# A change to a kernel

A Trainium2 kernel in raw Bass. Each change is traced through the code before it is run; then its result is given, and at the end why.

## The inputs

From the reference program:

~~~python
kernel_name = 'mk_decoder_preln_d1_seqx_r4_e7ee21'
~~~

The reference program's inputs, by name, type and shape:

~~~text
x: float32 [4, 1024, 256]
ctx_1024: float32 [4, 77, 256]
mask_BxSxS2_ik0: int32 [4, 1024, 77]
L0_attn_qkv_w: float32 [768, 256]
L0_attn_qkv_b: float32 [768]
L0_attn_out_w: float32 [256, 256]
L0_attn_out_b: float32 [256]
L0_xattn_Wq: float32 [256, 256]
L0_xattn_bq: float32 [256]
L0_xattn_Wk: float32 [256, 256]
L0_xattn_bk: float32 [256]
L0_xattn_Wv: float32 [256, 256]
L0_xattn_bv: float32 [256]
L0_xattn_Wo: float32 [256, 256]
L0_xattn_bo: float32 [256]
L0_ffn_index_b: int32 [512]
L0_ffn_index_t: int32 [512]
L0_ffn_sw1: float32 [128, 256]
L0_ffn_sb1: float32 [128]
L0_ffn_sw2: float32 [128, 256]
L0_ffn_sb2: float32 [128]
L0_ffn_sw3: float32 [256, 128]
L0_ffn_sb3: float32 [256]
L0_ffn_s_ln_g: float32 [128]
L0_ffn_s_ln_b: float32 [128]
L0_ffn_sg_w: float32 [1, 256]
L0_ffn_sg_b: float32 [1]
L0_ffn_eg_w: float32 [8, 256]
L0_ffn_eg_b: float32 [8]
L0_ffn_exp_bias: float32 [8]
L0_ffn_ew1: float32 [8, 128, 256]
L0_ffn_eb1: float32 [8, 128]
L0_ffn_ew2: float32 [8, 128, 256]
L0_ffn_eb2: float32 [8, 128]
L0_ffn_ew3: float32 [8, 256, 128]
L0_ffn_eb3: float32 [8, 256]
L0_ffn_sel_ln_g: float32 [128]
L0_ffn_sel_ln_b: float32 [128]
~~~

## The kernel

This version passes the check below. Parts that the changes do not touch are left out, as marked.

~~~python
from collections import namedtuple
from contextlib import ExitStack
import concourse.bass as bass
from concourse import mybir
F32 = mybir.dt.float32
BF16 = mybir.dt.bfloat16
I32 = mybir.dt.int32
U32 = mybir.dt.uint32
ALU = mybir.AluOpType
ACT = mybir.ActivationFunctionType
P = 128
NB, S, D = 4, 1024, 256
TPB = S // P
NT = NB * TPB
CH = D // P
NH, HD = 16, 16
HC = NH // CH
HV = HD + 1
RG = 4
KX = 77
HF = 128
NE = 8
MT = 512 // P
EPS = 1e-6
LN_EPS = 1e-5
FAR = 3e38
LOW = 1e30
XSCALE = 1.0 / 16.0
GT = 4
NG = NT // GT
GW = GT * P
# ... lines 32 to 37 stand in the diff
UB = 3
NMG = -(-NBLK // UB)
UNITS = (tuple(("F", g) for g in range(6)) + (("G", 0),) + tuple(("F", g) for g in range(6, NG - 1))
         + (("F", NG - 1),) + tuple(("M", k) for k in range(NMG)))
NU = len(UNITS)
AT = {u: n for n, u in enumerate(UNITS)}
GATHERED = AT[("G", 0)]
FIRST_M = AT[("M", 0)]
BIAS_ROWS = 64 + NE
# ... lines 47 to 49 left out
def wait(eng, sem, value):
    if value > 0:
        eng.wait_ge(sem, value)
def decoder_block(nc, A):
    ctx = ExitStack()
    with ctx:
        def sb(name, shape, dt=F32):
            return ctx.enter_context(nc.sbuf_tensor(name, shape, dt))
        def sem(name):
            return ctx.enter_context(nc.semaphore(name))
# ... lines 60 to 65 stand in the diff
        iota8 = sb("iota8", [P, NE])
# ... lines 67 to 89 left out
        y_bias = sb("y_bias", [P, D])
# ... lines 91 to 97 stand in the diff
        w_gate = sb("w_gate", [P, CH, NE + 1])
# ... lines 99 to 105 left out
        xmask = sb("xmask", [P, NT, KX], I32)
        xbias = sb("xbias", [P, 2, GT, KX])
# ... lines 108 to 115 left out
        neg_many = sb("neg_many", [P, AHEAD + 1])
# ... lines 117 to 121 left out
        h1t = sb("h1t", [P, 3, CH, GW])
# ... lines 123 to 135 stand in the diff
        sc = sb("sc", [P, 2, KX])
# ... lines 137 to 139 left out
        psum_ = sb("psum_", [P, 2])
        rsum = sb("rsum", [P, 2])
        prob_t = sb("prob_t", [KX, 2, P])
        def kt(slot, ch):
            return arena[:, slot, ch * GW:(ch + 1) * GW]
        def qall(slot, ch):
            return arena[:, slot, (CH + ch) * GW:(CH + ch + 1) * GW]
# ... lines 147 to 149 left out
        def qpair(slot, ch):
            k = 2 * CH + 2 * ch
            return arena[:, slot, k * GW:(k + 2) * GW].rearrange("p (s n) -> p s n", s=2)
        def ksum(slot, ch):
            return arena[:, 2, (CH * slot + ch) * GW:(CH * slot + ch + 1) * GW]
        def qkc(slot, ch):
            k = 2 * CH + CH * slot + ch
# ... lines 157 to 159 left out
                                  for n in range(4))
# ... lines 161 to 167 stand in the diff
        th = in_s[:, 512:1024]
        z_t = in_s[:, 1024:2048].rearrange("p (s n) -> p s n", s=2)
# ... lines 170 to 182 left out
        we_odd = [w_flat[:, 0:we_size], w_flat[:, we_size:2 * we_size], vp_flat[:, 0:we_size],
                  vp_flat[:, we_size:2 * we_size], rden_t[:, :, :].rearrange("p j d -> p (j d)")[:, 0:we_size],
# ... lines 185 to 187 left out
        token_u = sb("token_u", [P, NBLK], U32)
        ones16 = sb("ones16", [P, P], BF16)
        causal16 = sb("causal16", [P, P], BF16)
# ... lines 191 to 197 stand in the diff
        place = sb("place", [P, MT, NE])
# ... lines 199 to 208 stand in the diff
        m_r = sb("m_r", [P, NMG, GT])
# ... lines 210 to 231 left out
        pair_r = sb("pair_r", [P, MT])
# ... lines 233 to 239 stand in the diff
            sem(f"{n}_in") for n in ("b_qkv", "w_xk", "w_xq", "w_xo", "w_ffn", "w_moe"))
        w_qk_in = sem("w_qk_in")
        x_first = [sem(f"x_first{h}") for h in range(2)]
        x_in = [None] + [sem(f"x_in{g}") for g in range(1, NG)]
        rden_in = [sem(f"rden_in{j}") for j in range(GT)]
        mask_in = [sem(f"mask_in{g}") for g in range(2)]
        rows_stored = [sem(f"rows_stored{g}") for g in range(NG)]
        out_stored = sem("out_stored")
        (t1_done, qk_done, v_done, s_done, ktr_done, st_done, t2_done, sc_done, num_done, den_done, ptr_done,
         out_done, px_done, prep_pe, t3_done, x1_done, x12_done, ztr_done, y_done) = (
            sem(f"pe_{n}") for n in ("t1", "qk", "v", "s", "ktr", "st", "t2", "xscore", "num", "den", "ptr",
# ... lines 251 to 255 left out
        (x1_ready, x2_ready, stat_done, mv_ready, s_masked, qk_ready, qkc_ready, ksum_ready, state_ready,
         v_ready, max_done, nmx_ready, attn_ready, den_ready, rden_ready, rsum_done, xmask_ready, prep_dve,
         init_dve, first_stat, mv_first_ready, u_ready, z_ready, zstat_done, zmv_ready, out_ready) = (
            sem(f"dve_{n}") for n in ("x1", "x2", "stat", "mv", "s_masked", "qk", "qkc", "ksum", "state",
# ... lines 260 to 288 left out
        rows = A["rows"].rearrange("n (a d) -> (n a) d", a=2)[0:NT * P, :]
        rows_v = rows.rearrange("(t p) d -> t p d", p=P)
        rows_2 = A["rows"].rearrange("n (a d) -> (n a) d", a=2)
        hs_v = rows_2[NT * P:(NT + NBLK) * P, :].rearrange("(b p) d -> p b d", p=P)
        to_hs = rows_2[0:(NT + NBLK) * P, :]
        n_base = NB * S * 2 * D // BW
        to_base = A["rows"].rearrange("n d -> (n d)")[0:n_base * BW].rearrange("(n d) -> n d", d=BW)
        base_v = to_base[BASE_AT:BASE_AT + NBLK * P, :].rearrange("(b p) d -> p b d", p=P)
# ... lines 297 to 302 stand in the diff
            return 0 <= t < NT
        def odd_of(k):
            return [b for b in blocks_of(k) if 2 * b + 1 < NHALF]
        def blocks_of(k):
            return range(UB * k, min(UB * k + UB, NBLK))
# ... lines 308 to 315 left out
        def part_bank(n, lo):
            return 3 if lo else 0
        later_odd = [b for k in range(1, NMG) for b in odd_of(k)]
        def ahead(n, k):
            return sum(u[0] == k for u in UNITS[:n])
# ... lines 321 to 329 stand in the diff
        def parts(n):
            return ((0, size(n)),)
        def v_place(t):
# ... lines 333 to 340 stand in the diff
                sp.dma_start(dst, src).then_inc(done, 16)
# ... lines 342 to 350 left out
            for n in (1, 0, 2):
                part = slice(n * D, (n + 1) * D)
# ... lines 353 to 432 left out
        def _(pe):
            def transpose(dst, src):
                return pe.transpose(dst, src, ident[:, :])
            def tr_h1(t, dst):
                wait(pe, h1_ready, t + 1)
                for ch in range(CH):
                    mm = transpose(dst[:, ch * P:(ch + 1) * P], h1[:, t % 2, ch * P:(ch + 1) * P])
                mm.then_inc(t1_done, 1)
            def qk_block(g, blk, dst):
                wait(pe, h1t_ready, GT * (g + 1))
# ... lines 443 to 447 left out
            def values(t):
                wait(pe, h1t_ready, t + 1)
                for ch in range(CH):
                    mm = pe.matmul(v_place(t), h1t[:, (t // GT) % 3, ch, tok(t)], w_qkv[:, ch, 2 * D:3 * D],
                                   start=(ch == 0), stop=(ch == CH - 1))
                mm.then_inc(v_done, 1)
            def scores(t):
# ... lines 455 to 505 stand in the diff
                if is_tile(B):
# ... lines 507 to 510 left out
                    mm.then_inc(t2_done, 1)
# ... lines 512 to 518 stand in the diff
                    mm.then_inc(ktr_done, 1)
                if g < NG:
                    wait(pe, x1_ready, i - 1)
# ... lines 522 to 532 stand in the diff
                    for ch in range(CH):
# ... lines 534 to 570 stand in the diff
                    wait(pe, exp_done, B + 1)
# ... lines 572 to 574 left out
                if is_tile(M):
                    wait(pe, attn_ready, M + 1)
                    wait(pe, qk_ready, min(4 * NG, 4 * g + i % GT + 1))
                    if i == NT - 1:
                        pe.wait_ge(prep_dve, 6)
                    for ch in range(CH):
                        mm = pe.matmul(bank[0][:, 0:D], attn_t[:, M % 2, ch, :], w_out[:, ch, :],
                                       start=(ch == 0), stop=(ch == CH - 1))
# ... lines 583 to 592 stand in the diff
# ... lines 593 to 624 left out
            def centre_w3(pe):
                pe.wait_ge(prep_dve, 3)
                pe.matmul(bank[0][:, 0:D], lnb_wide[:, :], w_3[:, :], start=True, stop=False, skip_group_check=True)
                pe.matmul(bank[0][:, D:2 * D], mean128[:, :], w_3c[:, :], start=False, stop=True,
                          skip_group_check=True).then_inc(prep_pe, 1)
# ... lines 630 to 654 left out
            def gate_products(pe, n, half, expert=None, load_expert=None):
                if not 0 <= n < NU:
                    return
                if half == 0:
                    wait(pe, h3t_ready, 2 * (n + 1))
                    wait(pe, th_ready, dense(n))
                    wait(pe, z_ready, dense(n))
                    wait(pe, mz_ready, 2 * ahead(n, "M"))
                if is_dense(n):
                    for ch in range(CH):
                        mm = pe.matmul(sbank[2 + half][:, :], w_12[:, ch, half * HF:(half + 1) * HF], h3t[:, n % 2, ch, :],
                                       start=(ch == 0), stop=(ch == CH - 1))
                        if ch == CH - 1:
                            mm.then_inc((x1_done, x12_done)[half], 1)
                        if load_expert and half:
                            load_expert()
                else:
                    k = UNITS[n][1]
                    own = rows_of(n, half)
                    if half == 0:
                        pe.wait_ge(we_odd_in[min(k, 1)], 16 * 2 * (len(odd_of(0)) if k == 0 else len(later_odd)))
                    for j in range(own.start, own.stop):
                        b = UB * k + j
                        dst = sbank[2 + half][:, (j - own.start) * D:(j - own.start + 1) * D]
                        for ch in range(CH):
                            w = (we_12[:, bass.ds(expert[b], 1), ch, :].rearrange("p o n -> p (o n)"),
                                 we_odd[b][:, 2 * ch * HF:2 * (ch + 1) * HF])
                            for o in range(2):
                                at = slice(j * P + o * HB, j * P + (o + 1) * HB)
                                pe.matmul(dst[o * HB:(o + 1) * HB, :], h3t[:, n % 2, ch, at], w[o], start=(ch == 0),
                                          stop=False, skip_group_check=True)
                        for o in range(2):
                            hot = block_hot[:, 2 * b + o:2 * b + o + 1].to_broadcast([BIAS_ROWS, HB])
                            mm = pe.matmul(dst[o * HB:(o + 1) * HB, :], hot, be_16[:, 0:2 * HF],
                                           start=False, stop=True, skip_group_check=True)
                        if j + 1 < size(n):
                            load_expert()
                    mm.then_inc((mxa_done, x12_done)[half], 1)
                    if half == 1:
                        load_expert()
# ... lines 695 to 712 left out
            def y_products(pe, n, expert=None, load_expert=None):
# ... lines 714 to 723 left out
                for j in range(size(n)):
# ... lines 725 to 729 left out
                    else:
# ... lines 731 to 734 left out
                        for o in range(2):
                            at = slice(j * P + o * HB, j * P + (o + 1) * HB)
                            pe.matmul(dst[o * HB:(o + 1) * HB, :], z_t[:, n % 2, at], w[o], start=True, stop=False,
                                      skip_group_check=True)
# ... lines 739 to 755 left out
            def route_ranks(pe):
# ... lines 757 to 761 left out
                for m in range(MT - 1):
                    later = onehot16[:, m:m + 1, :].to_broadcast([P, MT - 1 - m, NE])
                    pe.matmul(bank[3][:, (m + 1) * NE:MT * NE], ones16[:, :], later, start=False, stop=False,
                              skip_group_check=True)
# ... lines 766 to 826 left out
        def _(act):
            def copy(dst, src):
                return act.activation(dst, src, ACT.Copy)
            def flat(t):
                return t.rearrange("p c n -> p (c n)")
# ... lines 832 to 835 left out
            def evict_h1(t, src):
                wait(act, t1_done, t + 1)
                copy(h1t[:, (t // GT) % 3, :, tok(t)], src[:, 0:D].rearrange("p (c n) -> p c n", c=CH))\
                    .then_inc(h1t_ready, 1)
            def parities(g, ch):
                for par in range(2):
                    wait(act, qk_ready, 4 * g + 3 + ch)
                    wait(act, s_done, GT * (g - 1))
                    act.activation(qpar(g % 2, ch, par), qall(g % 2, ch), ACT.Identity, scale=parity[:, par:par + 1])\
                        .then_inc(qpar_ready, 1)
            def step(act, i):
# ... lines 847 to 856 stand in the diff
                    copy(flat(h2t[:, B % 2]), bank[1][:, 0:D]).then_inc(h2t_ready, 1)
                if i > NT:
                    gates(i - NT - 1, 0)
                if is_tile(F):
                    if i == 0:
                        act.wait_ge(first_chain, 16)
                        norm_h1(F, nr_first[:, AHEAD:AHEAD + 1], r_first[:, AHEAD:AHEAD + 1])
                    else:
                        wait(act, nr_ready, i)
# ... lines 866 to 872 stand in the diff
                if is_tile(F):
                    evict_h1(F, bank[3])
                if g < NG and blk >= 2:
                    parities(g, blk - 2)
                if is_tile(B):
                    wait(act, nmx_ready, B + 1)
                    wait(act, ptr_done, B - 1)
                    wait(act, rsum_done, B - 1)
                    act.activation(prob[:, B % 2, :], sc[:, B % 2, :], ACT.Exp, bias=nmx[:, B % 2:B % 2 + 1], scale=XSCALE,
                                   accum_out=psum_[:, B % 2:B % 2 + 1]).then_inc(exp_done, 1)
                if is_tile(B):
                    wait(act, ptr_done, B + 1)
                    wait(act, px_done, B - 1)
                    copy(prob_t[:, B % 2, :], bank[1][0:KX, 0:P]).then_inc(pt_ready, 1)
# ... lines 887 to 897 left out
            def norm_h3(n):
                if kind(n) != "F":
                    return
                G = UNITS[n][1]
# ... lines 902 to 922 left out
            def gates(n, half):
# ... lines 924 to 932 left out
                elif is_moe(n):
                    k = UNITS[n][1]
                    own = rows_of(n, half)
# ... lines 936 to 1000 left out
        def _(dve):
            def heads(t):
                return t.rearrange("p (a s e) -> p a s e", s=2, e=HD)
            def qk_evict(n, src):
                g, blk = n // 4, n % 4
                wait(dve, qk_done, n + 1)
                wait(dve, s_done, GT * (g - 1))
                wait(dve, num_done, GT * (g - 2))
                cb = BLOCKS[blk]
                dst = kt(g % 2, blk) if blk < 2 else qall(g % 2, blk - 2)
                dve.tensor_scalar(dst, src[:, :], b_qk[:, cb:cb + 1], EPS, ALU.add, ALU.max).then_inc(qk_ready, 1)
            def v_evict(t):
                wait(dve, v_done, t + 1)
                wait(dve, num_done, t - 2)
                v_of = vp[:, t % 3].rearrange("p a (q e) -> p a q e", q=4)[:, :, 0:4:3, :]
                dve.tensor_tensor(v_of, heads(v_place(t)), heads(b_v[:, :]), ALU.add).then_inc(v_ready, 1)
            def sum_keys(g, ch):
# ... lines 1018 to 1021 left out
                dve.tensor_tensor_scan(ksum(g % 2, ch), kt(g % 2, ch), zero1[:, 0:1].to_broadcast([P, GW]), before,
                                       ALU.add, ALU.add).then_inc(ksum_ready, 1)
            def by_queries(g, ch):
                wait(dve, qk_ready, 4 * g + 3 + ch)
# ... lines 1026 to 1059 stand in the diff
                    dve.tensor_tensor(x[:, X1, :], bank[0][:, 0:D], x[:, X1, :], ALU.add).then_inc(x1_ready, 1)
# ... lines 1061 to 1065 left out
                if is_tile(X2):
                    norms.append((2, X2))
                    wait(dve, px_done, X2 + 1)
                    wait(dve, rsum_done, X2 + 1)
                    dve.scalar_tensor_tensor(out=x[:, X2, :], in0=bank[3][:, 0:D], scalar=rsum[:, X2 % 2:X2 % 2 + 1],
                                             in1=x[:, X2, :], op0=ALU.mult, op1=ALU.add).then_inc(x2_ready, 1)
                if i > NT:
                    z_variance(i - NT - 3)
                for k, t in norms:
# ... lines 1075 to 1078 left out
                    else:
                        wait(dve, x2_ready, t + 1)
# ... lines 1081 to 1084 left out
                if norms:
                    wait(dve, stat_done, i + 1)
                    for k, t in norms:
                        last = dve.bn_aggr(mv[:, i, k, :], stats[:, k, :])
# ... lines 1089 to 1105 stand in the diff
                    wait(dve, exp_done, B - 1)
                    dve.wait_ge(xbias_ready, B // GT + 1)
                    dve.tensor_tensor_reduce(sc[:, B % 2, :], bank[1][:, 0:KX], xbias[:, (B // GT) % 2, B % GT, :], 1.0, -LOW,
                                             ALU.add, ALU.max, mx[:, B % 2:B % 2 + 1]).then_inc(max_done, 1)
                if is_tile(B):
                    wait(dve, max_done, B + 1)
                    dve.tensor_scalar(nmx[:, B % 2:B % 2 + 1], mx[:, B % 2:B % 2 + 1], -XSCALE, None, ALU.mult)\
# ... lines 1113 to 1141 stand in the diff
                    if i == NT + 1:
# ... lines 1143 to 1145 left out
            def prep(dve):
                dve.wait_ge(w_ffn_in, 16 * 7)
                dve.tensor_copy(lnb_wide[:, :], ln_b[:, 0:1].to_broadcast([P, P])).then_inc(prep_dve, 1)
# ... lines 1149 to 1187 left out
            def gated(n):
# ... lines 1189 to 1198 left out
                elif is_moe(n):
                    k = UNITS[n][1]
                    for half in range(2):
                        own = rows_of(n, half)
# ... lines 1203 to 1250 left out
            def split_biases(part):
# ... lines 1252 to 1262 left out
                if part == 3:
                    rows = slice(0, BIAS_ROWS)
# ... lines 1265 to 1325 left out
            def block_rows():
                rows = slice(0, BIAS_ROWS)
# ... lines 1328 to 1363 left out
            dve.tensor_copy(bq_wide[:, :, :], b_xqkv[:, 0, :].unsqueeze(2).to_broadcast([P, CH, P])).then_inc(prep_dve, 1)
            for t in range(GT):
                dve.wait_ge(t1_done, t + 1)
                dve.tensor_copy(h1t[:, 0, :, tok(t)], bank[2 + t % 2][:, 0:D].rearrange("p (c n) -> p c n", c=CH))\
                    .then_inc(h1t_ready, 1)
            dve.wait_ge(b_qkv_in, 16 * 3)
            dve.tensor_scalar(b_qk[:, :], b_qk[:, :], EPS, None, ALU.add).then_inc(init_dve, 1)
            first_stats_of(GT, AHEAD)
            dve.wait_ge(init_dve, 1)
# ... lines 1373 to 1380 left out
            first_stats_of(AHEAD, AHEAD + 1)
            dve.wait_ge(consts_in, 16 * 6)
            dve.wait_ge(ident_xv_in, 16 * 2)
            dve.tensor_copy(ident16[:, :], ident[:, :]).then_inc(init_dve, 1)
            dve.memset(to_heads[:, :, :], 0.0).then_inc(init_dve, 1)
            dve.wait_ge(init_dve, 3)
# ... lines 1387 to 1394 stand in the diff
            z_variance(1)
# ... lines 1396 to 1426 left out
        def _(pool):
            first_chain_at = {0: 0, 2: 4, GT: 8, AHEAD: 12}
            def chain_first(lo, hi):
                n = hi - lo
                k = first_chain_at[lo]
                pool.wait_ge(mv_first_ready, hi)
# ... lines 1433 to 1437 left out
                pool.tensor_tensor(r_first[:, lo:hi], ve_first[:, lo:hi], neg_many[:, 0:n], ALU.pow)\
                    .then_inc(first_chain, 1)
                pool.wait_ge(first_chain, k + 3)
                pool.tensor_tensor(nr_first[:, lo:hi], nm_first[:, lo:hi], r_first[:, lo:hi], ALU.mult)\
# ... lines 1442 to 1462 stand in the diff
                    pool.tensor_scalar(ve[:, i, :], mv[:, i, :, 1], LN_EPS, 1.0, ALU.add, ALU.mult).then_inc(ve_ready, 1)
# ... lines 1464 to 1473 left out
                if is_tile(K):
                    wait(pool, h1_ready, K + 1)
                    pool.tensor_tensor(x[:, K, :], x[:, K, :], b_out[:, :], ALU.add).then_inc(x_biased, 1)
                if i % GT == 0 and i // GT < NG:
                    G = i // GT
                    if G == 0:
                        pool.wait_ge(prep_act, 7)
                    wait(pool, xmask_ready, G + 1)
                    off = (GT * G // TPB) * KX
                    pool.tensor_tensor(xbias[:, G % 2, :, :], xbias[:, G % 2, :, :],
                                       c_score[:, off:off + KX].unsqueeze(1).to_broadcast([P, GT, KX]), ALU.add)\
                        .then_inc(xbias_ready, 1)
            def norm_h3(n):
                if kind(n) != "F":
                    return
                G = UNITS[n][1]
# ... lines 1490 to 1499 left out
            def bias_tiles(n):
                if kind(n) == "F":
                    G = UNITS[n][1]
# ... lines 1503 to 1530 left out
            def at(q):
# ... lines 1532 to 1627 left out
def kernel(**inputs):
# ... lines 1629 to 1634 left out
    both = lambda n, axis=1: np.concatenate([a[n + "1"], a[n + "2"]], axis=axis)
# ... lines 1636 to 1673 left out
    A = {k: nc.dram_tensor(f"in_{k}", v.shape, mybir.dt.from_np(v.dtype), kind="ExternalInput").ap()
         for k, v in arrays.items()}
    A["rows"] = nc.dram_tensor("rows", (NB * S, 2 * D), F32, kind="Internal").ap()
    A["out"] = nc.dram_tensor("out_0", (NB * S, D), F32, kind="ExternalOutput").ap()
# ... lines 1678 to 1680 left out
~~~

## The check

Each version is built for the chip and then run in the instruction-level simulator with its race detector on. The run must end, and the outputs must be finite and agree with the reference within bounds. A version can fail by a data race, a semaphore race, a deadlock, NaN or inf, wrong values, a read of memory that it has not written, or a refusal by the build. The simulator fills memory that was never written with NaN and refuses most reads of bytes that still belong to an earlier tile.

## Change 1, to the kernel above

~~~diff
--- before.py
+++ after.py
@@ -32,6 +32,8 @@
 AHEAD = 8
 BLOCKS = (2, 3, 0, 1)
 NS = NT + 5
+CK = P // 2
+NOM = slice(D, D + P)
 HB = P // 2
 NHALF = 2 * MT + NE - 1
 NBLK = -(-NHALF // 2)
@@ -60,6 +62,7 @@
         ident = sb("ident", [P, P])
         ident16 = sb("ident16", [P, P], BF16)
         causal = sb("causal", [P, P])
+        causal_ck = sb("causal_ck", [P, CK])
         own_wide = sb("own_wide", [P, HC * HV])
         to_heads = sb("to_heads", [P, CH, 32])
         parity = sb("parity", [P, 2])
@@ -91,7 +94,6 @@
         we_12 = sb("we_12", [P, NE, CH, 2 * HF])
         we_3 = sb("we_3", [P, NE, D])
         be = sb("be", [BIAS_ROWS, 2 * HF + D])
-        be_rest = sb("be_rest", [BIAS_ROWS, 2 * HF + D])
         be_mid = sb("be_mid", [BIAS_ROWS, 2 * HF + D], BF16)
         be_16 = sb("be_16", [BIAS_ROWS, 2 * HF + D], BF16)
         own_expert = sb("own_expert", [BIAS_ROWS, NE])
@@ -123,13 +125,18 @@
         arena = sb("arena", [P, 3, 4 * CH * GW])
         vp = sb("vp", [P, 3, NH // 2, 2 * 2 * HD])
         k_tok = sb("k_tok", [P, 2, D])
-        state = sb("state", [P, 3, CH, 2, HD])
-        state_wide = sb("state_wide", [P, 2, CH, RG, 2 * HD])
-        own_pair = sb("own_pair", [P, RG])
+        state = sb("state", [P, 3, 2, CH, 2 * HD])
+        state_wide = sb("state_wide", [P, 2, 2, CH, RG, 2 * HD])
+        own_block = sb("own_block", [P, RG, 2 * HD])
+        late = state_wide[:, :, :, :, :, :].rearrange("p s k c r e -> p (s k c r e)")
+        be_rest = late[0:BIAS_ROWS, 0:2 * HF + D]
+        over = late[:, 512:512 + NE * 2 * MT].rearrange("p (e k) -> p e k", e=NE)
+        past = late[:, 576:576 + 2 * NBLK * NE].rearrange("p (b e) -> p b e", e=NE)
+        block_oh = late[0:BIAS_ROWS, 704:704 + 2 * NBLK * NE].rearrange("p (b e) -> p b e", e=NE)
         den = sb("den", [P, P])
         rden = sb("rden", [P, P])
         rden_t = sb("rden_t", [P, GT, D])
-        s_t = sb("s_t", [P, RG, 4, P])
+        s_t = sb("s_t", [P, 2, RG, 4, CK])
         attn_t = sb("attn_t", [P, 2, CH, P])
         h2 = sb("h2", [P, 2, D])
         h2t = sb("h2t", [P, 2, CH, P])
@@ -161,7 +168,7 @@
         ctx_t, xk_t, xv_t = (prep_[:, 4 * CH * D + n * CH * NB * KX:4 * CH * D + (n + 1) * CH * NB * KX]
                              .rearrange("p (c n) -> p c n", c=CH) for n in range(3))
         in_h = h1t[:, :, :, :].rearrange("p s c n -> p (s c n)")
-        in_s = s_t[:, :, :, :].rearrange("p r a n -> p (r a n)")
+        in_s = s_t[:, :, :, :, :].rearrange("p s r a n -> p (s r a n)")
         h3 = in_h[:, 0:1024].rearrange("p (j d) -> p j d", j=GT)
         h3t = in_h[:, 1024:3072].rearrange("p (s c n) -> p s c n", s=2, c=CH)
         hx = in_s[:, 0:512]
@@ -191,7 +198,6 @@
         one1 = sb("one1", [P, 1])
         iota16 = sb("iota16", [P, 2 * NBLK])
         iota64 = sb("iota64", [P, 2 * MT])
-        over = sb("over", [P, NE, 2 * MT])
         blocks = sb("blocks", [P, NE])
         end_block = sb("end_block", [P, NE])
         base = sb("base", [P, NE])
@@ -199,10 +205,8 @@
         slot_f = sb("slot_f", [P, MT])
         slot_u = sb("slot_u", [P, MT], U32)
         slot_y = sb("slot_y", [P, MT], U32)
-        past = sb("past", [P, 2 * NBLK, NE])
         block_e = sb("block_e", [P, 2 * NBLK])
         block_i = sb("block_i", [P, 2 * NBLK], I32)
-        block_oh = sb("block_oh", [BIAS_ROWS, 2 * NBLK, NE])
         block_sum = sb("block_sum", [BIAS_ROWS, 2 * NBLK])
         block_hot = sb("block_hot", [BIAS_ROWS, 2 * NBLK], BF16)
         m_ve = sb("m_ve", [P, GT])
@@ -233,7 +237,8 @@
         mix = sb("mix", [P, MT, 2])
         g_zstats = sb("g_zstats", [P, MT, 6])
         g_zmv = sb("g_zmv", [P, MT, 2])
-        sbank = [ctx.enter_context(nc.psum_tensor(f"sbank{i}", [P, 512], F32)) for i in range(RG)]
+        sall = ctx.enter_context(nc.psum_tensor("sbank", [P, RG, 512], F32))
+        sbank = [sall[:, r, :] for r in range(RG)]
         bank = [ctx.enter_context(nc.psum_tensor(f"bank{i}", [P, 512], F32)) for i in range(4)]
         ident_xv_in, consts_in, ones_set = sem("ident_xv_in"), sem("consts_in"), sem("ones_set")
         b_qkv_in, w_xk_in, w_xq_in, w_xo_in, w_ffn_in, w_moe_in = (
@@ -297,6 +302,11 @@
         block = ctx.enter_context(nc.Block())
         def tok(t):
             return slice((t % GT) * P, (t % GT + 1) * P)
+        def part(t, c):
+            first = (t % GT) * P + c * CK
+            return slice(first, first + CK)
+        def chunk(c):
+            return slice(c * CK, (c + 1) * CK)
         def starts(t):
             return t % TPB == 0
         def is_tile(t):
@@ -321,9 +331,9 @@
         def dense(n):
             return ahead(n, "F") + ahead(n, "G")
         def on_dve(t):
-            return 2 * t + (t == NT)
+            return t + (t == NT)
         def on_act(t):
-            return 2 * t - (t == NT)
+            return t - (t == NT)
         def rows_of(n, half):
             first = (size(n) + 1) // 2
             return slice(first * half, size(n) if half else first)
@@ -333,8 +343,10 @@
             return bank[2][:, D:2 * D] if t else bank[0][:, 0:D]
         def rows_ahead(n):
             return sum(size(u) for u in range(n))
-        def updates(t):
-            return t - t // TPB
+        def states(t):
+            return 2 * t - t // TPB
+        def sums_of(c):
+            return sbank[2 + c][:, D + P:D + P + CH * 2 * HD]
         @block.sync
         def _(sp):
             def load(dst, src, done):
@@ -455,51 +467,69 @@
                 slot = (t // GT) % 2
                 wait(pe, qk_ready, 4 * (t // GT) + 2)
                 wait(pe, qpar_ready, 4 * (t // GT + 1))
-                wait(pe, s_masked, 2 * t)
-                wait(pe, s_copied, 2 * t)
+                wait(pe, s_masked, t)
+                wait(pe, s_copied, t)
+                wait(pe, attn_ready, t)
+                wait(pe, state_ready, states(t + 1))
                 for ch in range(CH):
-                    for r in range(RG):
-                        rows = slice(32 * r, 32 * r + 32)
-                        both = sbank[r][:, 2 * ch * P:2 * (ch + 1) * P].rearrange("p (s n) -> p s n", s=2)
-                        mm = pe.matmul(both, kt(slot, ch)[rows, tok(t)], qpair(slot, ch)[rows, :, tok(t)],
-                                       start=True, stop=True)
+                    for c in range(2):
+                        for r in range(RG):
+                            rows = slice(32 * r, 32 * r + 32)
+                            both = sbank[r][chunk(c), 2 * ch * CK:2 * (ch + 1) * CK].rearrange("p (s n) -> p s n", s=2)
+                            mm = pe.matmul(both, kt(slot, ch)[rows, part(t, c)], qpair(slot, ch)[rows, :, part(t, c)],
+                                           start=True, stop=True)
                 mm.then_inc(s_done, 1)
             def denominators(g):
                 wait(pe, qkc_ready, 2 * g + 2)
                 wait(pe, den_ready, g)
-                wait(pe, ktok_ready, GT * g + 1)
-                wait(pe, v_ready, GT * g + 2)
+                wait(pe, h1t_ready, min(GT * g + AHEAD + 1, NT))
+                wait(pe, x2_ready, GT * g - 3)
                 for ch in range(CH):
                     for j in range(GT):
-                        mm = pe.matmul(bank[2][32 * j:32 * j + 32, D:D + P], to_heads[:, ch, :],
+                        mm = pe.matmul(bank[3][32 * j:32 * j + 32, D:D + P], to_heads[:, ch, :],
                                        qkc(g % 2, ch)[:, tok(j)], start=(ch == 0), stop=(ch == CH - 1),
                                        skip_group_check=True)
                 mm.then_inc(den_done, 1)
             def from_state(t):
                 slot = (t // GT) % 2
-                wait(pe, h1t_ready, min(t + 1 + AHEAD + 1, NT))
-                wait(pe, x2_ready, t - 2)
-                wait(pe, wide_ready, updates(t))
-                for ch in range(CH):
-                    pe.matmul(bank[3][:, ch * P:(ch + 1) * P],
-                              state_wide[:, (t - 1) % 2, ch, :, :].rearrange("p r e -> p (r e)"),
-                              qall(slot, ch)[:, tok(t)], start=(ch == 0), stop=False, skip_group_check=True)
+                wait(pe, s_copied, on_act(t + 1))
+                wait(pe, s_masked, on_dve(t + (t == NT - 1)))
+                wait(pe, wide_ready, t + 1)
+                for c in range(1 if starts(t) else 0, 2):
+                    for ch in range(CH):
+                        for r in range(RG):
+                            at = D + ch * CK
+                            pe.matmul(sbank[2 + c][32 * r:32 * r + 32, at:at + CK], state_wide[:, t % 2, c, ch, r, :],
+                                      qall(slot, ch)[:, part(t, c)], start=(ch == 0), stop=False, skip_group_check=True)
             def numerators(t):
-                wait(pe, h1t_ready, min(t + 1 + AHEAD + 1, NT))
-                wait(pe, x2_ready, t - 2)
                 first = starts(t)
                 wait(pe, s_masked, on_dve(t + 1))
                 wait(pe, s_pooled, on_act(t + 1))
                 wait(pe, v_ready, t + 1)
                 for ch in range(CH):
                     for par in range(2):
+                        for c in range(2):
+                            for r in range(RG):
+                                head = HC * ch + 2 * r + par
+                                at = D + ch * CK
+                                v_of = vp[chunk(c), t % 3, head // 2, 32 * par:32 * par + 32]
+                                mm = pe.matmul(sbank[2 + c][32 * r:32 * r + 32, at:at + CK], v_of,
+                                               s_t[chunk(c), t % 2, r, 2 * ch + par, :],
+                                               start=(first and c + ch + par == 0),
+                                               stop=(ch + par == 2), skip_group_check=True)
+                mm.then_inc(num_done, 1)
+            def key_values(t):
+                wait(pe, ktok_ready, t + 1)
+                wait(pe, v_ready, t + 1)
+                wait(pe, s_copied, on_act(t))
+                for ch in range(CH):
+                    for c in range(2 if (t + 1) % TPB else 1):
                         for r in range(RG):
-                            head = HC * ch + 2 * r + par
-                            v_of = vp[:, t % 3, head // 2, 32 * par:32 * par + 32]
-                            mm = pe.matmul(bank[3][32 * r:32 * r + 32, ch * P:(ch + 1) * P], v_of,
-                                           s_t[:, r, 2 * ch + par, :], start=(first and ch + par == 0),
-                                           stop=(ch + par == 2), skip_group_check=True)
-                mm.then_inc(num_done, 1)
+                            v_of = vp[chunk(c), t % 3, RG * ch + r, :].rearrange("p (q e) -> p q e", q=4)[:, 0:4:3, :]
+                            mm = pe.matmul(sums_of(c)[32 * r:32 * r + 32, ch * 2 * HD:(ch + 1) * 2 * HD],
+                                           k_tok[chunk(c), t % 2, ch * P + 32 * r:ch * P + 32 * r + 32], v_of,
+                                           start=True, stop=True, skip_group_check=True)
+                mm.then_inc(st_done, 1)
             def step(pe, i):
                 K, M, B, F, V = i, i - 1, i - 3, i + AHEAD, i + 1
                 g = i // GT + 1
@@ -512,7 +542,6 @@
                 if is_tile(K):
                     wait(pe, qk_ready, 4 * (K // GT) + 2)
                     wait(pe, ktok_ready, K)
-                    wait(pe, den_ready, -(-K // GT))
                     wait(pe, v_ready, K + 1)
                     for ch in range(CH):
                         mm = transpose(bank[2][:, ch * P:(ch + 1) * P], kt((K // GT) % 2, ch)[:, tok(K)])
@@ -522,11 +551,6 @@
                     qk_block(g, i % GT, bank[0])
                 if i > NT:
                     gate_products(pe, i - NT - 1, 0)
-                if is_tile(F):
-                    wait(pe, x2_ready, i - 3)
-                    wait(pe, attn_ready, M)
-                    wait(pe, state_ready, 2 * updates(K))
-                    tr_h1(F, bank[3])
                 if is_tile(B):
                     wait(pe, h2t_ready, B + 1)
                     off = (B // TPB) * KX
@@ -534,37 +558,28 @@
                         mm = pe.matmul(bank[1][:, 0:KX], h2t[:, B % 2, ch, :], w_score[:, ch, off:off + KX],
                                        start=(ch == 0), stop=(ch == CH - 1))
                     mm.then_inc(sc_done, 1)
-                if is_tile(V):
-                    wait(pe, ktok_ready, K + 1)
-                    values(V)
-                if i > NT:
-                    gate_products(pe, i - NT - 1, 1)
-                if is_tile(M) and not starts(M):
-                    from_state(M)
                 if i == NT - 1:
                     wait(pe, x1_ready, i - 1)
                     wait(pe, qk_ready, 4 * NG)
                     centre_w3(pe)
                 if is_tile(M):
+                    from_state(M)
                     numerators(M)
-                if is_tile(K) and (K + 1) % TPB:
-                    wait(pe, ktok_ready, K + 1)
-                    wait(pe, x2_ready, i - 3)
-                    wait(pe, h1t_ready, min(i + AHEAD + 1, NT))
-                    wait(pe, v_ready, K + 1)
-                    for ch in range(CH):
-                        for r in range(RG):
-                            col = D + ch * 2 * HD
-                            v_of = vp[:, K % 3, RG * ch + r, :].rearrange("p (q e) -> p q e", q=4)[:, 0:4:3, :]
-                            mm = pe.matmul(bank[3][32 * r:32 * r + 32, col:col + 2 * HD],
-                                           k_tok[:, K % 2, ch * P + 32 * r:ch * P + 32 * r + 32], v_of,
-                                           start=True, stop=True, skip_group_check=True)
-                    mm.then_inc(st_done, 1)
-                if is_tile(K) and K % GT == 0:
-                    denominators(K // GT)
                 if i == 0:
                     pe.wait_ge(prep_act, 7)
                     pe.wait_ge(prep_dve, 5)
+                if is_tile(K):
+                    key_values(K)
+                if i > NT:
+                    gate_products(pe, i - NT - 1, 1)
+                if is_tile(F):
+                    wait(pe, x2_ready, i - 3)
+                    tr_h1(F, bank[3])
+                if is_tile(V):
+                    wait(pe, ktok_ready, K + 1)
+                    values(V)
+                if is_tile(K) and K % GT == 0:
+                    denominators(K // GT)
                 if is_tile(K):
                     scores(K)
                 if is_tile(B):
@@ -583,10 +598,10 @@
                     mm.then_inc(out_done, 1)
                 if is_tile(B):
                     wait(pe, pt_ready, B + 1)
-                    if is_tile(M):
-                        wait(pe, attn_ready, M + 1)
+                    wait(pe, x2_ready, B)
+                    wait(pe, h1t_ready, min(i + AHEAD + 1, NT))
                     if is_tile(K):
-                        wait(pe, state_ready, 2 * updates(K + 1))
+                        wait(pe, den_ready, K // GT + 1)
                     pe.matmul(bank[3][:, 0:D], prob_t[:, B % 2, :], w_value[0:KX, B // TPB, :], start=True, stop=True)\
                         .then_inc(px_done, 1)
                 if i >= NT:
@@ -847,10 +862,11 @@
                 K, M, B, F = i, i - 1, i - 3, i + AHEAD
                 g, blk = i // GT + 1, i % GT
                 if is_tile(M):
-                    for r in range(on_act(M + 1) - on_act(M)):
+                    if on_act(M + 1) > on_act(M):
                         wait(act, s_done, M + 1)
-                        wait(act, num_done, M)
-                        copy(flat(s_t[:, r, :, :]), sbank[r][:, :]).then_inc(s_copied, 1)
+                        wait(act, num_done, M - 1)
+                        copy(s_t[:, M % 2, 2:RG, :, :].rearrange("p r a n -> p r (a n)"), sall[:, 2:RG, 0:4 * CK])\
+                            .then_inc(s_copied, 1)
                 if is_tile(B):
                     wait(act, t2_done, B + 1)
                     wait(act, sc_done, B - 1)
@@ -866,7 +882,7 @@
                         norm_h1(F, nr[:, i - 1, 0:1], rr[:, i - 1, 0:1])
                 if is_tile(K):
                     wait(act, ktr_done, K + 1)
-                    wait(act, st_done, updates(K - 1))
+                    wait(act, st_done, K - 1)
                     copy(k_tok[:, K % 2, :], bank[2][:, 0:D]).then_inc(ktok_ready, 1)
                 if i == NT - 1:
                     norm_h3(0)
@@ -1026,34 +1042,35 @@
                 wait(dve, ksum_ready, 2 * g + ch + 1)
                 wait(dve, den_done, g - 1)
                 dve.tensor_tensor(qkc(g % 2, ch), ksum(g % 2, ch), qall(g % 2, ch), ALU.mult).then_inc(qkc_ready, 1)
-            def new_state(t):
-                u = updates(t)
-                wait(dve, st_done, u + 1)
-                wait(dve, wide_ready, updates(t - 2))
-                wait(dve, state_ready, 2 * u)
-                added = bank[3][:, D:D + CH * 2 * HD].rearrange("p (c s e) -> p c s e", c=CH, s=2)
-                for par in range(2):
-                    own = parity[:, par:par + 1]
-                    now = state[:, t % 3, :, par, :]
-                    if starts(t):
-                        dve.tensor_scalar(now, added[:, :, par, :], own, None, ALU.mult).then_inc(state_ready, 1)
-                    else:
-                        dve.scalar_tensor_tensor(out=now, in0=added[:, :, par, :], scalar=own,
-                                                 in1=state[:, (t - 1) % 3, :, par, :], op0=ALU.mult, op1=ALU.add)\
-                            .then_inc(state_ready, 1)
-            def mask_scores(t, lo=0, hi=RG):
-                own = range(on_act(t + 1) - on_act(t), RG)
-                for r in own[lo:hi]:
-                    wait(dve, s_done, t + 1)
-                    wait(dve, num_done, t)
-                    dve.tensor_tensor(s_t[:, r, :, :], sbank[r][:, :].rearrange("p (s q) -> p s q", s=4),
-                                      causal[:, :].unsqueeze(1).to_broadcast([P, 4, P]), ALU.mult)\
-                        .then_inc(s_masked, 1)
+            def inner_state(t):
+                wait(dve, st_done, t + 1)
+                wait(dve, wide_ready, t - 1)
+                wait(dve, state_ready, states(t))
+                now = state[:, t % 3, 1, :, :].rearrange("p c e -> p (c e)")
+                if starts(t):
+                    dve.tensor_copy(now, sums_of(0)).then_inc(state_ready, 1)
+                else:
+                    dve.tensor_tensor(now, sums_of(0), state[:, t % 3, 0, :, :].rearrange("p c e -> p (c e)"), ALU.add)\
+                        .then_inc(state_ready, 1)
+            def next_state(t):
+                wait(dve, state_ready, states(t) + 1)
+                wait(dve, wide_ready, t - 1)
+                dve.tensor_tensor(state[:, (t + 1) % 3, 0, :, :].rearrange("p c e -> p (c e)"), sums_of(1),
+                                  state[:, t % 3, 1, :, :].rearrange("p c e -> p (c e)"), ALU.add).then_inc(state_ready, 1)
+            def mask_scores(t, r):
+                wait(dve, s_done, t + 1)
+                wait(dve, num_done, t - 1)
+                dve.tensor_tensor(s_t[:, t % 2, r:r + 2, :, :],
+                                  sall[:, r:r + 2, 0:4 * CK].rearrange("p r (a n) -> p r a n", a=4),
+                                  causal_ck[:, :].unsqueeze(1).unsqueeze(1).to_broadcast([P, 2, 4, CK]), ALU.mult)\
+                    .then_inc(s_masked, 1)
             def step(dve, i):
                 K, M, X1, B, X2, V, L = i, i - 1, i - 2, i - 3, i - 4, i + 1, i + AHEAD + 1
                 g = i // GT + 1
                 if is_tile(M):
-                    mask_scores(M, 0, 1 if i < NT else RG)
+                    mask_scores(M, 0)
+                    if i == NT:
+                        mask_scores(M, 2)
                 if is_tile(X1):
                     wait(dve, out_done, X1 + 1)
                     wait(dve, x_biased, X1 + 1)
@@ -1089,17 +1106,6 @@
                     last.then_inc(mv_ready, 1)
                 if g < NG:
                     qk_evict(4 * g + i % GT, bank[0])
-                if is_tile(M) and i < NT:
-                    mask_scores(M, 1)
-                if is_tile(V):
-                    v_evict(V)
-                if i % GT == 0 and i // GT < NG:
-                    G = i // GT
-                    wait(dve, xbias_ready, G - 1)
-                    wait(dve, max_done, GT * (G - 1))
-                    dve.wait_ge(mask_in[GT * G // (NT // 2)], 16)
-                    dve.tensor_scalar(xbias[:, G % 2, :, :], xmask[:, GT * G:GT * (G + 1), :], 0, -FAR,
-                                      ALU.is_equal, ALU.mult).then_inc(xmask_ready, 1)
                 if is_tile(B):
                     dve.wait_ge(init_pool, 1)
                     dve.wait_ge(sc_done, B + 1)
@@ -1113,29 +1119,42 @@
                         .then_inc(nmx_ready, 1)
                 if i == NT - 1:
                     centre_w3()
+                if is_tile(M):
+                    wait(dve, num_done, M + 1)
+                    dve.wait_ge(rden_in[M % GT], 16 * CH * (M // GT + 1))
+                    if is_tile(K):
+                        wait(dve, st_done, K + 1)
+                    wait(dve, out_done, M - 1)
+                    dve.tensor_tensor(attn_t[:, M % 2, :, :].rearrange("p c (k n) -> p k c n", k=2),
+                                      sall[:, 2:RG, NOM].rearrange("p k (c n) -> p k c n", c=CH),
+                                      rden_t[:, M % GT, :].rearrange("p (c k n) -> p k c n", c=CH, k=2), ALU.mult)\
+                        .then_inc(attn_ready, 1)
+                if is_tile(K):
+                    inner_state(K)
+                if is_tile(B):
+                    wait(dve, exp_done, B + 1)
+                    dve.reciprocal(rsum[:, B % 2:B % 2 + 1], psum_[:, B % 2:B % 2 + 1]).then_inc(rsum_done, 1)
+                if is_tile(K) and (K + 1) % TPB:
+                    next_state(K)
+                if i % GT == 0 and i // GT < NG:
+                    G = i // GT
+                    wait(dve, xbias_ready, G - 1)
+                    wait(dve, max_done, GT * (G - 1))
+                    dve.wait_ge(mask_in[GT * G // (NT // 2)], 16)
+                    dve.tensor_scalar(xbias[:, G % 2, :, :], xmask[:, GT * G:GT * (G + 1), :], 0, -FAR,
+                                      ALU.is_equal, ALU.mult).then_inc(xmask_ready, 1)
                 if g < NG:
                     if i % GT in (1, 2):
                         sum_keys(g, i % GT - 1)
                     if i % GT == 3:
                         by_queries(g, 0)
-                if is_tile(M):
-                    wait(dve, num_done, M + 1)
-                    dve.wait_ge(rden_in[M % GT], 16 * CH * (M // GT + 1))
-                    if is_tile(K):
-                        wait(dve, st_done, updates(K + 1))
-                    wait(dve, out_done, M - 1)
-                    dve.tensor_tensor(attn_t[:, M % 2, :, :].rearrange("p c n -> p (c n)"), bank[3][:, 0:D],
-                                      rden_t[:, M % GT, :], ALU.mult).then_inc(attn_ready, 1)
-                if is_tile(K) and (K + 1) % TPB:
-                    new_state(K)
-                if is_tile(B):
-                    wait(dve, exp_done, B + 1)
-                    dve.reciprocal(rsum[:, B % 2:B % 2 + 1], psum_[:, B % 2:B % 2 + 1]).then_inc(rsum_done, 1)
+                if is_tile(V):
+                    v_evict(V)
                 if g < NG and i % GT == 3:
                     by_queries(g, 1)
                 if is_tile(K) and K % GT == 0:
                     wait(dve, den_done, K // GT + 1)
-                    dve.tensor_scalar(den[:, :], bank[2][:, D:D + P], EPS, None, ALU.max).then_inc(den_ready, 1)
+                    dve.tensor_scalar(den[:, :], bank[3][:, D:D + P], EPS, None, ALU.max).then_inc(den_ready, 1)
                     dve.wait_ge(den_ready, K // GT + 1)
                     dve.reciprocal(rden[:, :], den[:, :]).then_inc(rden_ready, 1)
                 if i >= NT:
@@ -1387,8 +1406,11 @@
             own = own_wide[:, :].rearrange("p (h v) -> p h v", h=HC)[:, :, HD]
             for ch in range(CH):
                 dve.tensor_copy(to_heads[:, ch, HC * ch:HC * (ch + 1)], own).then_inc(init_dve, 1)
-            pairs = own_wide[:, :].rearrange("p (r s v) -> p r s v", r=RG, s=2)[:, :, :, HD]
-            dve.tensor_tensor(own_pair[:, :], pairs[:, :, 0], pairs[:, :, 1], ALU.add).then_inc(init_dve, 1)
+            dve.tensor_copy(own_block[:, :, :].rearrange("p r (s e) -> p (r s) e", s=2),
+                            own_wide[:, :].rearrange("p (h v) -> p h v", h=HC)[:, :, 0:HD]).then_inc(init_dve, 1)
+            for c in range(2):
+                dve.tensor_copy(causal_ck[chunk(c), :], causal[chunk(c), chunk(c)]).then_inc(init_dve, 1)
+            dve.wait_ge(init_dve, 8)
             prep(dve)
             for i in range(NT + 4):
                 step(dve, i)
@@ -1442,21 +1464,22 @@
                     .then_inc(first_chain, 1)
             def step(pool, i):
                 K, M, X1, X2, L = i, i - 1, i - 2, i - 4, i + AHEAD + 1
-                if is_tile(M) and (M + 1) % TPB:
+                if is_tile(M):
                     if M == 0:
-                        pool.wait_ge(init_dve, 6)
-                    wait(pool, state_ready, 2 * updates(M + 1))
-                    wait(pool, num_done, M)
-                    pool.tensor_tensor(state_wide[:, M % 2, :, :, :],
-                                       state[:, M % 3, :, :, :].rearrange("p c s e -> p c (s e)").unsqueeze(2)
-                                       .to_broadcast([P, CH, RG, 2 * HD]),
-                                       own_pair[:, :].unsqueeze(1).unsqueeze(3).to_broadcast([P, CH, RG, 2 * HD]),
+                        pool.wait_ge(init_dve, 8)
+                    c = 1 if starts(M) else 0
+                    n = (2 - c) * CH
+                    wait(pool, state_ready, states(M) + 1)
+                    wait(pool, num_done, M - 1)
+                    pool.tensor_tensor(state_wide[:, M % 2, c:2, :, :, :].rearrange("p k c r e -> p (k c) r e"),
+                                       state[:, M % 3, c:2, :, :].rearrange("p k c e -> p (k c) e").unsqueeze(2)
+                                       .to_broadcast([P, n, RG, 2 * HD]),
+                                       own_block[:, :, :].unsqueeze(1).to_broadcast([P, n, RG, 2 * HD]),
                                        ALU.mult).then_inc(wide_ready, 1)
-                if is_tile(M):
-                    for r in range(on_act(M + 1) - on_act(M)):
-                        wait(pool, s_copied, 2 * M + r + 1)
-                        pool.tensor_tensor(s_t[:, r, :, :], s_t[:, r, :, :],
-                                           causal[:, :].unsqueeze(1).to_broadcast([P, 4, P]), ALU.mult)\
+                    if on_act(M + 1) > on_act(M):
+                        wait(pool, s_copied, M + 1)
+                        scored = s_t[:, M % 2, 2:RG, :, :].rearrange("p r a n -> p (r a) n")
+                        pool.tensor_tensor(scored, scored, causal_ck[:, :].unsqueeze(1).to_broadcast([P, 8, CK]), ALU.mult)\
                             .then_inc(s_pooled, 1)
                 if is_tile(X1) or is_tile(L) or is_tile(X2):
                     wait(pool, mv_ready, i + 1)
~~~

### Trace

1. The diff in order.
   - Constants: CK=64 and NOM=256:384.
   - SBUF: `causal_ck` and `own_block` are new. `state` and `state_wide` get a half-tile axis. `be_rest`, `over`, `past` and `block_oh` become views of `state_wide`. `s_t` gets two slots.
   - PSUM: the four score banks become one tensor `sall`. Helpers `part`, `chunk`, `states`, `sums_of` are new.
   - PE: scores, denominators (now in bank[3]), from_state, numerators and key_values change; the step is reordered.
   - ACT: one copy per tile, and a new `st_done` count.
   - DVE: inner_state, next_state, two-bank mask, reordered step, new init.
   - Pool: widening on every tile, one mask op.

2. Views. `state_wide` holds 2·2·2·4·32 = 1024 words. NHALF=15 and NBLK=8, so `be_rest` is 0:512, `over` 512:576, `past` 576:704, `block_oh` 704:832. They are disjoint and inside. Their writers are mostly left out. A DVE writer after step NT comes behind `wait(dve, num_done, M + 1)` with value 32, which follows the last from_state. A call site earlier than that would not be covered; none is printed.

3. Space. Added: 256 + 496 + 768 + 2048 = 3568 bytes per partition. Removed: 2048 + 256 + 512 + 512 = 3328. Growth is 240 bytes; the total cannot be formed.

4. Score bank layout: scores 0:256, numerators 256:384, sums 384:448, all in 512. PSUM takes 4+4 banks, which is exactly eight. Can one DVE or ACT operand cover two banks? The Trainium skill's advanced-details page says TRN2 allows reading several PSUM banks with one instruction. The dims are P plus at most three, as in the old widening op.

5. Do different row tiles meet in one bank? Scores use rows 32r only into bank r. Numerators and key_values use rows of chunk c only into bank 2+c. from_state uses all rows, after `wait(pe, s_copied, on_act(t + 1))`. Scores to banks 2 and 3 follow attn_ready t and state_ready states(t+1), hence after num_done and st_done. No unordered pair appears.

6. Accumulation bits. The PSUM page says a first matmul clears the bank × written quadrants. from_state with ch=0 clears quadrant r of bank 2+c; ch=1 finds its bits clear and overwrites; numerators add. For a starting tile, bank 2 has no from_state, and `start=(first and c + ch + par == 0)` clears it at c=0; bank 3 had from_state with c=1. key_values clears bits after numerators, leaving the data. All 128 numerator columns of both banks are written before attn reads them.

7. Arithmetic. Queries of half 0 use state slot 0 plus keys of half 0. Half 1 uses slot 1, which is slot 0 plus sums_of(0), plus keys of half 1. next_state adds sums_of(1). `causal_ck[chunk(c)] = causal[chunk(c), chunk(c)]` matches key partitions and query columns. `own_block` takes columns 0:16 of each head in `own_wide`, where printed old code took column 16. The host array is left out; the name suggests equal columns, but this stays unseen.

8. Counters. states(t)=2t−t//8: states(0)=0, states(1)=2, states(8)=15, states(32)=60. Tiles 7, 15, 23, 31 add one each and the rest two, giving 60. Wide rises once per tile. s_masked before tile t is t, and 33 at the end, since DVE masks both pairs at i=32; s_copied ends at 31. from_state(31) waits on_dve(32)=33 and on_act(32)=31, both met.

9. Slot reuse. state[(t+1)%3] was last read for tile t−2: `wait(dve, wide_ready, t - 1)` covers 0..t−2. state_wide[M%2] was read by from_state(M−2): `num_done, M - 1` closes it. s_t has the same M−1 wait on ACT and t−1 on DVE. vp slot t%3 awaits num_done t−2, and key_values(t−3) is ahead of that on PE, where matmuls complete in order. k_tok awaits st_done K−1, now counted for every tile.

10. Does bank[3] collide between the den read on DVE and the next tr_h1? For i=4, px waits `den_ready, K // GT + 1`, so step 5 is safe. At i=0 there is no px, and tr_h1(9) in step 1 waits only h1_ready, since its x2_ready wait has the value −2 and is not emitted. But from_state(0) and numerators(0) stand ahead; the latter waits s_masked 1, and DVE issues that mask after its own `dve.wait_ge(den_ready, 1)`. Ordered. denominators itself waits the h1 eviction of F and x2 of K−4.

11. Bank[2]: denominators left it, so dropping the den wait before the key transpose is matched. values waits `ktok_ready, K + 1`, and the next transpose waits v_ready K+1.

12. Deadlock, middle step i=9. The DVE order is mask, x1, x2, norms, qk_evict, max, attn(8), inner(9), rsum(6), next(9), v_evict(10). attn needs num_done 9 and st_done 10. PE gets there with wide 9 (from inner(8), DVE step 8), s_pooled 9, and ktok 10. rsum needs Exp(6), behind evict_h1(17), whose tr_h1 follows key_values on PE and does not need next(9). scores(9) then needs attn 9 and state 19−1=states(10)=19. DVE reaches both. Pool's xbias waits for the moved xmask at i=8; the first user of that group is B=8 at i=11. No cycle.

13. Start: `pe.wait_ge(prep_act, 7)` moved ahead of tr_h1(8). If ACT's preparation came after evict_h1(8) this would stall; ACT's calls are left out. The removed order already let no score write go before it, and DVE's `prep(dve)` precedes its loop.

14. End, i=32. attn(31) needs num_done 32; PE waits attn_ready 32 before the output product, and gate_products into sbank[2] only begins at i=33. inner_state(31) was awaited by scores(31) through 60. `s_t` slots are reused as hx, th and z_t after num_done 32 through the PE chain.

15. New names: `part` in sync and in split_biases is local there; `late` is defined after `state_wide`. init_dve counts 1, 2, 3, 5, 6, 8, matching both waits for 8. `causal_ck` is written before the loop.

16. Weighing. No printed line fails. What remains is unseen: users of the late views, the values in `own_wide`, the memory total, ACT's preparation order. The riskiest new access is the from_state write into banks still holding scores, closed by the s_copied and s_masked waits, with the den read of bank[3] second. The forecast is that the version will pass.

Verdict before the run: it passes the check (chance of passing: 75 in 100).

### Result

The version passed the check. It also gave the right result on a Trainium2 chip.

## Why change 1 passed

A near version failed with a data race:

~~~text
PsumBankConflict: PSUM bank conflict (core 0): PE WRITE(sbank) and the earlier DVE READ(sbank) both use PSUM bank 2, partitions 0-31, and nothing orders them: the earlier instruction is DVE instruction #620 and engine PE is only synchronized with DVE instructions through #617.
Prior Instruction I-8010 : DVE TensorTensor wait:S[pe_num]>=30 out=[dt.float32@s_t_set+1536:[[2048, 128], [1, 512]]] in=[dt.float32@sbank_set+1024:[[2048, 128], [512, 2], [1, 256]], dt.float32@causal_ck_set:[[64, 128], [0, 2], [0, 4], [1, 64]]] op=AluOpType.mult  update:S[dve_s_masked]++1
[cut]
~~~

From that version to this one:

~~~diff
--- before.py
+++ after.py
@@ -494,4 +494,5 @@
                 slot = (t // GT) % 2
                 wait(pe, s_copied, on_act(t + 1))
+                wait(pe, s_masked, on_dve(t + (t == NT - 1)))
                 wait(pe, wide_ready, t + 1)
                 for c in range(1 if starts(t) else 0, 2):
~~~

The rule comes from the message and the PSUM page: two engines must not touch one PSUM bank and partition quadrant unless something orders them.

`from_state` writes the numerator columns of banks 2 and 3, which still hold the tile's scores. For most tiles ACT drains those banks, and `wait(pe, s_copied, on_act(t + 1))` covers that read. Tile 31 differs. At i = 32 DVE runs `mask_scores(M, 2)` on banks 2 and 3, and there is no ACT copy. on_act(31) and on_act(32) are both 31, so the s_copied wait is already met by tile 30. `wait(pe, wide_ready, t + 1)` does not help: it follows the states, which are ready before the mask.

The added line closes this. At t = 31 it waits for on_dve(32) = 33, which counts the second mask of the last tile.

The near version lacks only that line. Its message names DVE #620, a TensorTensor with `wait:S[pe_num]>=30` writing `s_t_set+1536`. That is tile 31 (num_done t−1), slot 1 (1024) plus r = 2 (512), hence `mask_scores(31, 2)`. PE is synchronized with DVE only through #617. The PE write is not named; it is very likely the first c = 0 matmul of `from_state(31)`, in bank 2, partitions 0-31.

The trace in hindsight. Steps 8 and 16 decided it. Step 8 computed the wait values 33 and 31 for tile 31; step 16 chose this write and both waits as the riskiest place.

Step 5 rested the order on "`wait(pe, s_copied, on_act(t + 1))`", which does not cover tile 31; step 8 supplied the missing s_masked wait.

Step 12 is false in "19−1=states(10)=19": states(10) is 20−1 = 19, so its conclusion stands.

Steps 2, 13 and the `own_wide` part of step 7 rested on left-out lines. The pass settles those doubts and the SBUF fit for this build, and the reported correct chip run settles the values there.

To carry over. When a PSUM bank that is drained by one engine for most tiles also receives new matmul writes, check the exceptional tile whose drain moves to another engine, and evaluate each wait's count there to see whether it really advances.
